# A change to a kernel

A Trainium2 kernel in Tile. Each change is traced through the code before it is run; then its result is given, and at the end why.

## The inputs

From the reference program:

~~~python
kernel_name = 'mk_pixart_seq_d1_seqx_r4_5fe24f'
~~~

The reference program's inputs, by name, type and shape:

~~~text
x: float32 [16, 256, 256]
cond_1024: float32 [16, 256]
ctx_1024: float32 [16, 256, 256]
L0_xcond_W_mod: float32 [256, 1536]
L0_xcond_b_mod: float32 [1536]
L0_xcond_W_qkv: float32 [256, 768]
L0_xcond_b_qkv: float32 [768]
L0_xcond_W_proj: float32 [256, 256]
L0_xcond_b_proj: float32 [256]
L0_xcond_W_qc: float32 [256, 256]
L0_xcond_b_qc: float32 [256]
L0_xcond_W_kvc: float32 [256, 512]
L0_xcond_b_kvc: float32 [512]
L0_xcond_W_cproj: float32 [256, 256]
L0_xcond_b_cproj: float32 [256]
L0_xcond_W_mlp1: float32 [256, 1024]
L0_xcond_b_mlp1: float32 [1024]
L0_xcond_W_mlp2: float32 [1024, 256]
L0_xcond_b_mlp2: float32 [256]
~~~

## The kernel

This version passes the check below. Parts that the changes do not touch are left out, as marked.

~~~python
from collections import defaultdict
from itertools import islice, zip_longest
from contextlib import ExitStack
import concourse.bass as bass
import concourse.tile as tile
from concourse import mybir
from concourse.masks import make_identity
from concourse._compat import with_exitstack
F32 = mybir.dt.float32
F32R = mybir.dt.float32r
AF = mybir.ActivationFunctionType
ALU = mybir.AluOpType
AX = mybir.AxisListType
P = 128
EPS = 1e-6
@with_exitstack
def pixart_block(
    ctx: ExitStack,
    tc: tile.TileContext,
    x, cond, ctxt,
    W_mod, b_mod, W_qkv, W_proj, b_proj, W_qc, W_kvc,
    W_cproj, b_cproj, W_mlp1, W_mlp2, b_mlp2, bias_rows,
    out,
):
    nc = tc.nc
    B, N, H = x.shape
    NH = 16
    HD = H // NH
    SCALE = HD ** -0.5
    NT = N // P
    KC = H // P
    MLP = W_mlp1.shape[1]
    NF = MLP // P
    class InOrder:
        def __init__(self, eng, on):
            self.eng, self.on = eng, on
        def __getattr__(self, op):
            f = getattr(self.eng, op)
            def issue(*a, **k):
                i = f(*a, **k)
                return tc.keep_in_program_order(i) if self.on else i
            return issue
    E_ = {'M': ((-46, -37, -26, -24, -20, -20, -18), (-24, -17, -10, -8, 1, 1, 1), (-3, 1, 4, 7, 9, 9, 9), (8, 11, 13, 15)), 'LN': {'s': 'pool', 'c': 'pool', 'q': 'pool'}, 'ON': (1, 1, 1), 'H': (7, 11, 14, 15), 'AP': 23, 'DV': (1, 2), 'E': (-14, -6, -2, 2), 'HP': (1, 0, 2), 'W1P': [(-9, 2), (-8, 2), (-7, 2), (-6, 2), (-4, 5), (-4, 7), (-3, 1), (-3, 5)], 'W2P': [(-4, 5), (-4, 7), (-3, 2), (-3, 4), (-3, 6), (-3, 7), (-2, 0), (-2, 2), (-2, 4), (-2, 6), (-1, 0)], 'PRE': 'z0qp z0kp load ld2 ld3 rest L0a L0b silu b9 brow turn b2 L0f scale hik lok T0t shift b1 T0h T0l hiq one0a loq hiv bk K0a K0m L1a L1n lov L2a L2b bq K0h K0x K0y L1e K0l K0s Q0a Q0m Q0h Q0x0 Q0y0a T1t Q0l Q0s0 Q0r ldm T1h V0a V0b z1qa T1l bv L2c z1kp L3a L3b L3p L3c K1a K1b', 'SL': {(-1, 0): 'Q1a Q1b K1x K1y K1l K1s', (-1, 1): 'T2t T2h T2p V1a Q1x Q1y Q1l Q1s', (-1, 2): 'V1b rest', (-1, 3): 'rest z2ka', (-1, 4): 'M0 rest one1 ld4', (-1, 5): 'K2a vone', (-1, 6): 'K2m z2qa', (-1, 7): 'cpm2 c1 one2', (0, 0): 'cpm0 rest', (0, 1): 'rest', (0, 4): 'rest', (1, 0): 'rest', (1, 2): 'rest', (1, 4): 'rest'}}
    PE = InOrder(nc.tensor, True)
    ACT, DVE, POOL, SP = (InOrder(e, True) for e in (nc.scalar, nc.vector, nc.gpsimd, nc.sync))
    const = ctx.enter_context(tc.tile_pool(name="const", bufs=1))
    work = ctx.enter_context(tc.tile_pool(name="work", bufs=2))
    dram = ctx.enter_context(tc.tile_pool(name="dram", bufs=2, space=bass.MemoryType.DRAM))
    psum = ctx.enter_context(tc.tile_pool(name="psum", bufs=2, space=bass.MemoryType.PSUM))
    LONG, SHORT = "gen", "tr"
    def ps_gen(name, tag=SHORT):
        return psum.tile([P, 512], F32, tag=tag, name=name, bufs=1 if tag == LONG else 3)
    zw = work.tile([P, 2, 256], F32, tag="R", name="zw", bufs=1)[:, 0]
    DVE.memset(zw, 0.0)
    wz = const.tile([P, P], F32, name="wz")
    DVE.memset(wz, 0.0)
    ident = const.tile([P, P], F32, name="ident")
    make_identity(nc, ident)
    mxs = const.tile([P, 4, 80], F32, name="mxs")
    POOL.memset(mxs, 0.0)
    mxs = [mxs[:, i] for i in range(4)]
    mhalf = const.tile([P, 2], F32, name="mhalf")
    POOL.memset(mhalf, -0.5)
    def gap(pool, n, name):
        pool.tile([P, n // 4], F32, tag=name, name=name, bufs=1)
    APART = 16
    big, qks = [], []
    for i in range(3):
        if i == 2:
            gap(const, 64, "gap_w2")
        t = const.tile([P, 16 * N + APART], F32R, name=f"big{i}")
        big.append(t[:, :16 * N].rearrange("p (s a n) -> p s a n", s=2, n=N))
        qks.append([t[:, c:c + 8 * N].rearrange("p (a n) -> p a n", n=N) for c in (0, 8 * N + APART)])
    vts = [const.tile([P, NT, NH, 32], F32, name=f"v{i}") for i in range(3)]
    wt = const.tile([P, 16 * H + 2 * APART], F32R, name="wself")
    wself = wt[:, :16 * H].rearrange("p (a h) -> p a h", h=H)
    wtok = wt[:, 8 * H + 2 * APART:].rearrange("p (a h) -> p a h", h=H)
    cb = const.tile([P, H], F32, name="cb")
    ones = cb[:8]
    DVE.memset(ones, 1.0)
    sw = work.tile([P, 2, 256], F32, tag="y", name="sw", bufs=1)
# ... lines 82 to 85 left out
    ct_ = work.tile([B, 2, H], F32, tag="qkh", name="c_sb", bufs=3)
# ... lines 87 to 89 left out
    X = {}
    def tok(ap, b):
        return ap[b].rearrange("(t p) h -> p t h", p=P)
    def load_x(b):
        X[b] = work.tile([P, NT, H], F32, tag="x", name=f"x_{b}", bufs=6)
        SP.dma_start(X[b], tok(x, b))
    brow = const.tile([32, P], F32, name="brow")
    def stage(w_ap, c0, name, tag="pt", bufs=5, t=None, q=SP):
        if t is None:
            t = work.tile([P, KC, H], F32, tag=tag, name=name, bufs=bufs)
        q.dma_start(t, w_ap[:, c0:c0 + H].rearrange("(k p) c -> p k c", p=P))
        return t
    def apart(w):
        return w.rearrange("p k (q c) -> p k c q", c=KC)
    def chunks_of(w):
        return w.rearrange("p k (c q) -> p k c q", c=KC)
    def split(hi, lo, src, eng=POOL, hp=0):
        (DVE, POOL, ACT)[E_['HP'][hp]].tensor_copy(hi, src) if E_['HP'][hp] < 2 else ACT.copy(hi, src)
        eng.tensor_tensor(lo, src, hi, ALU.subtract)
    def stage_rows(t, w_ap):
        for i in range(4):
            r = i % 2 * P + i // 2 * 64
            SP.dma_start(t[32 * i:32 * i + 32], w_ap[r:r + 64].rearrange("(g q) c -> q g c", q=32))
    def wtile(name, c):
        return [const.tile([P, KC, c], F32R, name=f"{name}{s}") for s in ("h", "l")]
# ... lines 115 to 118 left out
    cpT = const.tile([P, 12, B], F32, name="cpT")
    bqkv = const.tile([P, 6, B], F32, name="bqkv")
    sc1 = const.tile([P, 2, 2, B], F32, name="sc1")
    bT = const.tile([P, 32], F32, name="bT")
    bP = const.tile([P, 2, 2, KC], F32, name="bP")
    sT = const.tile([P, KC, B], F32, name="sT")
    gd = dram.tile([B, 4, H], F32, name="gd", bufs=1)
    cd = dram.tile([1, H], F32, name="cd", bufs=1)
    st = psum.tile([P, 2, 512], F32, tag="st", name="st", bufs=1)
    sp = psum.tile([P, 2, 512], F32, tag="s", name="s", bufs=1)
    spots = []
    def cols(dst, src, rhs, bias, name, stack=False, more=0.0):
        pst = st[:, len(spots) % 2, 2 * B * len(spots):]
        spots.append(name)
        n = 0
        for w in src:
            for t in range(w.shape[2] // P):
                for k in range(KC):
                    PE.matmul(pst[:, n * B:n * B + P], w[:, k, t::2] if stack else w[:, k, t * P:(t + 1) * P], rhs[:, k],
                              start=(k == 0), stop=(k == KC - 1))
                n += 1
        DVE.scalar_tensor_tensor(dst, pst[:, :n * B].rearrange("p (n b) -> p n b", b=B), more,
                                 bias.unsqueeze(2).to_broadcast([P, n, B]), ALU.add, ALU.add)
    def busy(n, where):
        for _ in range(n):
            PE.matmul(where[:, :P], zw[:, :P], zw[:, :P], start=True, stop=True)
    ts = [work.tile([P, 2, KC, H], F32, tag="pt", name=f"wf{i}", bufs=5) for i in range(3)]
    wm0, wm1, wk, wq, wv = (ts[i // 2][:, i % 2] for i in range(5))
    dummy = const.tile([P, 2], F32, name="dummy")
    def f_load():
        X[0] = work.tile([P, NT, H], F32, tag="x", name="x_0", bufs=6)
        ACT.dma_start(X[0], tok(x, 0))
        for i, r in enumerate((BQKV, BQC)):
            ACT.dma_start(bP[:, i], bias_rows[r:r + 4].rearrange("(s r) (q c) -> (r q) s c", r=2, c=KC))
        stage(W_mod, H, "", t=wm1)
        SP.dma_start(brow, bias_rows)
        stage(W_qkv, H, "", t=wk)
        stage(W_mod, 0, "", t=wm0)
        stage(W_qkv, 0, "", t=wq)
        load_x(1)
        stage(W_qkv, 2 * H, "", t=wv)
    def f_silu():
        ACT.activation(dummy, mhalf, AF.Tanh)
        ACT.activation(th, c_sb, AF.Tanh, scale=0.5)
        DVE.scalar_tensor_tensor(th, th, 1.0, c_sb, ALU.add, ALU.mult)
    def f_turn():
        pst = st[:, 1, 480:]
        for k in range(KC):
            PE.transpose(pst[:, k * B:(k + 1) * B], th[:, k * P:(k + 1) * P], ident[:B, :B])
        for dst in (sw[:, :, :B], sT):
            ACT.mul(dst, pst[:, :KC * B].rearrange("p (k b) -> p k b", k=KC), 0.5)
    def f_brow():
        pst = sp[:, 1, :32]
        PE.transpose(pst[:, :32], brow, ident[:32, :32])
        ACT.copy(bT, pst[:, :32])
    def f_scale():
        cols(sc1[:, 0], [wm1], sw, bT[:, BMOD + 2:BMOD + 4], "scale", more=1.0)
    def f_shift():
        cols(shT[:, :, :B], [wm0], sw, bT[:, BMOD:BMOD + 2], "shift")
    def f_b(i):
        w = (wq, wk, wv)[i]
        cols(bqkv[:, 2 * i:2 * i + 2], [w], shT, bP[:, 0, i] if i < 2 else bT[:, BQKV + 4:BQKV + 6],
             "b" + "qkv"[i], i < 2)
    def f_hi(i):
        src, dst = (wq, wk, wv)[i], (Wq, Wk, Wv)[i][0]
        if i < 2:
            src, dst = apart(src), chunks_of(dst)
        ACT.copy(dst, src)
    def f_lo(i):
        w = (Wq, Wk, Wv)[i]
        if i < 2:
            POOL.tensor_tensor(chunks_of(w[1]), apart((wq, wk)[i]), chunks_of(w[0]), ALU.subtract)
        else:
            POOL.tensor_tensor(w[1], wv, w[0], ALU.subtract)
    def f_mod_load():
        for k, w in ((0, wm0), (2, wm1)):
            stage(W_mod, (3 + k // 2) * H, "", t=w)
    def f_mod(k):
        pst = ps_gen(f"cpm{k}", SHORT)
        for n in range(KC):
            for i in range(KC):
                PE.matmul(pst[:, n * B:(n + 1) * B], (wm0, wm1)[k // 2][:, i, n * P:(n + 1) * P], sT[:, i],
                          start=(i == 0), stop=(i == KC - 1))
        DVE.tensor_tensor(cpT[:, 6 + k:8 + k], pst[:, :KC * B].rearrange("p (n b) -> p n b", b=B),
                          bT[:, BMOD + 6 + k:BMOD + 8 + k].unsqueeze(2).to_broadcast([P, KC, B]), ALU.add)
        if k:
            DVE.tensor_scalar(sc1[:, 1], cpT[:, 8:10], 1.0, None, ALU.add)
    def setup_rest():
        gb = work.tile([B, 2, 2, H], F32, tag="pt", name="gb", bufs=5)
        gA, bb = gb[:, 0], gb[:, 1]
        cs = work.tile([1, 2, H], F32, tag="xg", name="cs")
# ... lines 210 to 213 left out
        SP.dma_start(bc, b_cproj.partition_broadcast(1))
        wcp = stage(W_cproj, 0, "wcp_f", "x1", 6)
        yield
        pst = ps_gen("ps_ga")
# ... lines 218 to 243 left out
        yield
        wqc, wvc = stage(W_qc, 0, "wqc_f", "c", 2), stage(W_kvc, H, "wvc_f", "x1", 6)
        split(chunks_of(Wkc[0]), chunks_of(Wkc[1]), apart(wkc))
        yield
# ... lines 248 to 254 left out
    def layernorm(src, name):
        o = Box()
        def stats():
            o.st = work.tile([P, NT, 6], F32, tag="bnst", bufs=4, name=f"st_{name}")
            for t in range(NT):
                DVE.bn_stats(o.st[:, t], src()[:, t])
        def rstd(power=True):
            o.mv = work.tile([P, NT, 2], F32, tag="bnmv", bufs=4, name=f"mv_{name}")
            for t in range(NT):
                DVE.bn_aggr(o.mv[:, t], o.st[:, t])
            o.rs = work.tile([P, NT], F32, tag="rstd", bufs=4, name=f"rs_{name}")
            if power:
                o.pow()
        def pow():
            POOL.tensor_scalar(o.rs, o.mv[:, :, 1], EPS, None, ALU.add)
            POOL.tensor_tensor(o.rs, o.rs, mhalf, ALU.pow)
        def apply(eng=E_['LN'].get(name[0])):
            o.xn = work.tile([P, NT, H], F32, tag="xn", name=f"xn_{name}", bufs=3)
            for t in range(NT):
                if eng == "act":
                    ACT.activation(o.xn[:, t], src()[:, t], AF.Identity, bias=o.nb[:, t:t + 1],
                                   scale=o.rs[:, t:t + 1])
                else:
                    (DVE if eng == "dve" else POOL).tensor_scalar(
                        o.xn[:, t], src()[:, t], o.mv[:, t, 0:1], o.rs[:, t:t + 1],
                        ALU.subtract, ALU.mult)
        def apply_half(t, eng=POOL):
            if t == 0:
                o.xn = work.tile([P, NT, H], F32, tag="xn", name=f"xn_{name}", bufs=3)
                eng.tensor_scalar(o.xn[:, t], src()[:, t], o.mv[:, t, 0:1], o.rs[:, t:t + 1],
                                   ALU.subtract, ALU.mult)
            else:
                ACT.activation(o.xn[:, t], src()[:, t], AF.Identity, bias=o.nb[:, t:t + 1],
                               scale=o.rs[:, t:t + 1])
        def rstd_bias():
            rstd(False)
            o.nb = work.tile([P, NT], F32, tag="rstd", name=f"nb_{name}", bufs=4)
            DVE.tensor_scalar(o.nb, o.mv[:, :, 0], -1.0, None, ALU.mult)
            pow()
            POOL.tensor_tensor(o.nb, o.nb, o.rs, ALU.mult)
        o.rstd_bias = rstd_bias
        def apply_bias():
            o.nb = work.tile([P, NT], F32, tag="rstd", name=f"nb_{name}", bufs=4)
            DVE.scalar_tensor_tensor(o.nb, o.mv[:, :, 0], -1.0, o.rs, ALU.mult, ALU.mult)
        o.apply_half, o.apply_bias = apply_half, apply_bias
        def stat(t):
            if t == 0:
                o.st = work.tile([P, NT, 6], F32, tag="bnst", bufs=4, name=f"st_{name}")
            DVE.bn_stats(o.st[:, t], src()[:, t])
        o.steps, o.pow, o.stat = [stats, rstd, apply], pow, stat
        return o
    def transposed(src, name, scale=None, pool=False):
        o = Box()
        def place():
            o.ps = ps_gen(f"psT_{name}", SHORT)
        def turn(fs=range(KC)):
            if len(fs) == KC:
                place()
            for f in fs:
                for t in range(NT):
                    PE.transpose(o.ps[:, f * N + t * P:f * N + (t + 1) * P],
                                 src()[:, t, f * P:(f + 1) * P], ident)
        def half(h, behind=None):
            rows = slice(64 * h, 64 * h + 64)
            for f in range(KC):
                for t in range(NT):
                    c = f * N + t * P + 64 * h
                    i = PE.transpose(o.ps[:, c:c + 64], src()[rows, t, f * P:(f + 1) * P], ident[rows, rows])
                    if behind is not None:
                        tc.add_manual_dep(i.ins, behind.ins.name, mybir.DependencyInfo(
                            mybir.DependencyClass.Sync, mybir.DependencyReason.DATA), reason="lanes of one bank")
                        behind = None
                    yield i
        o.half = half
        def high():
            hi = work.tile([P, KC, N], F32R, tag="xTh", name=f"xTh_{name}", bufs=4)
            lo = work.tile([P, KC, N], F32R, tag="xTl", name=f"xTl_{name}", bufs=4)
            o.xT = (hi, lo)
            if scale is None:
                ACT.copy(hi.rearrange("p k n -> p (k n)"), o.ps)
            else:
                for f in range(KC):
                    ACT.activation(hi[:, f], o.ps[:, f * N:(f + 1) * N], AF.Identity, scale=scale[f])
        def low():
            hi, lo = o.xT
            if scale is None:
                DVE.tensor_tensor(lo.rearrange("p k n -> p (k n)"), o.ps,
                                  hi.rearrange("p k n -> p (k n)"), ALU.subtract)
            else:
                for f in range(KC):
                    DVE.scalar_tensor_tensor(lo[:, f], o.ps[:, f * N:(f + 1) * N], scale[f],
                                             hi[:, f], ALU.mult, ALU.subtract)
        def full():
            o.y = work.tile([P, KC, N], F32, tag="y", name=f"y_{name}", bufs=1)
            if scale is None:
                ACT.copy(o.y.rearrange("p k n -> p (k n)"), o.ps)
            else:
                for f in range(KC):
                    ACT.activation(o.y[:, f], o.ps[:, f * N:(f + 1) * N], AF.Identity, scale=scale[f])
        def rest_pool():
            hi, lo = o.xT
            POOL.tensor_tensor(lo, o.y, hi, ALU.subtract)
        def low_pool():
            full()
            rest_pool()
# ... lines 360 to 363 left out
        return o
    def mm3(dst, W, f, xT):
        n = 0
        for k in range(KC):
            for a, b in ((W[0], xT[0]), (W[0], xT[1]), (W[1], xT[0])):
                PE.matmul(dst, a[:, k, f * P:(f + 1) * P], b[:, k],
                          start=(n == 0), stop=(n == 3 * KC - 1))
                n += 1
    def mm3_tok(dst, xT, t, W, kn=KC, start=True, stop=True):
        n = 0
        for k in range(kn):
            for a, b in ((xT[0], W[0]), (xT[0], W[1]), (xT[1], W[0])):
                PE.matmul(dst, a[:, k, t * P:(t + 1) * P], b[:, k],
                          start=(start and n == 0), stop=(stop and n == 3 * kn - 1))
                n += 1
    def lane(o, half):
        rows = slice(half * 64, half * 64 + 64)
        for low in (False, True):
            for f in range(2):
                for k in range(KC):
                    for a, b in (((1, 0),) if low else ((0, 0), (0, 1))):
                        xT, W = o.src.xT, o.W
                        x_, w_ = xT[a][rows, k], W[b][rows, k]
                        if o.tok:
                            x_ = x_[:, f * P:(f + 1) * P]
# ... lines 389 to 393 left out
                        if half and o.behind:
                            tc.add_manual_dep(i.ins, o.behind.ins.name, mybir.DependencyInfo(
# ... lines 396 to 399 left out
    def begin_of(x):
        x.ps, x.fresh, x.behind = ps_gen(f"ps_{x.name}", LONG if x.tok else SHORT), True, None
    def side_by_side(x, y):
        return [lane(o, half) if o else iter(()) for half, o in enumerate((x, y))]
    def lanes(x, y):
        if x:
            begin_of(x)
        return zip_longest(*side_by_side(x, y))
    def uneven(pair, n0=12, n1=12):
        run(zip_longest(*(islice(p, n) for p, n in zip(pair, (n0, n1)))))
    def run(steps, n=12):
        for _ in islice(steps, n):
            pass
    def to_stack(W, src, bias, dst, which, name):
        o = Box()
        lo_row = (2, 1)[which]
        o.W, o.src, o.tok, o.name = W, src, False, name
        def first():
            o.ps = ps_gen(f"ps_{name}", SHORT)
            mm3(o.ps[:, 0:N], W, 0, src.xT)
        def third():
            mm3(o.ps[:, N:], W, 1, src.xT)
        def second():
            third()
            high()
        def high():
            o.hi = work.tile([P, KC, N], F32R, tag="qkh", name=f"h_{name}", bufs=3)
            for f in range(KC):
                i = ACT.activation(o.hi[:, f], o.ps[:, f * N:(f + 1) * N], AF.Identity, bias=bias[f])
                if f == 0:
                    o.copied = i
        def low():
            if name == "k0":
                gap(work, 64, "gap_l")
            o.lo = work.tile([P, KC, N], F32R, tag="qkl", name=f"l_{name}", bufs=3)
            if name == "k0":
                gap(work, 192 + 128, "gap_mx")
            for f in range(KC):
                DVE.scalar_tensor_tensor(o.lo[:, f], o.ps[:, f * N:(f + 1) * N], bias[f], o.hi[:, f],
                                         ALU.add, ALU.subtract)
        def low_pool():
            o.lo = work.tile([P, KC, N], F32R, tag="qkl", name=f"l_{name}", bufs=3)
            y = work.tile([P, KC, N], F32, tag="y", name=f"y_{name}", bufs=1)
            for f in range(KC):
                ACT.activation(y[:, f], o.ps[:, f * N:(f + 1) * N], AF.Identity, bias=bias[f])
            POOL.tensor_tensor(o.lo, y, o.hi, ALU.subtract)
        def send(part, q=SP):
            row = (0, 3 - lo_row, lo_row)[part]
            q.dma_start(dst[row:row + 4 * 31 + 1:4].bitcast(F32), (o.hi if part < 2 else o.lo).bitcast(F32))
        def send_some(part, gs, q=SP):
            row, src = (0, 3 - lo_row, lo_row)[part], o.hi if part < 2 else o.lo
            for g in gs:
                q.dma_start(dst[row:row + 4 * 31 + 1:4, 2 * g:2 * g + 2].bitcast(F32),
                            src[g:g + 4 * 31 + 1:4].bitcast(F32))
        o.send, o.send_some = send, send_some
        def low_shared():
            o.lo = work.tile([P, KC, N], F32R, tag="qkl", name=f"l_{name}", bufs=3)
            DVE.scalar_tensor_tensor(o.lo[:, 0], o.ps[:, 0:N], bias[0], o.hi[:, 0], ALU.add, ALU.subtract)
            y = work.tile([P, KC, N], F32, tag="y", name=f"y_{name}", bufs=1)[:, 1]
            ACT.activation(y, o.ps[:, N:], AF.Identity, bias=bias[1])
            o.y = y
        def low_rest():
            POOL.tensor_tensor(o.lo[:, 1], o.y, o.hi[:, 1], ALU.subtract)
        o.low_shared, o.low_rest = low_shared, low_rest
        o.parts = [first, second, low]
# ... lines 465 to 471 left out
    def to_v(W, src, vt, name):
        o = Box()
        o.W, o.src, o.tok, o.name = W, src, True, f"v_{name}"
        def first():
            o.ps = ps_gen(f"psv_{name}", LONG)
            mm3_tok(o.ps[:, 0:H], src.xT, 0, W)
        def second():
            mm3_tok(o.ps[:, H:], src.xT, 1, W)
            keep()
        def keep():
            ACT.copy(vt[:, :, :, 0:2 * HD:2], o.ps.rearrange("p (t h i) -> p t h i", t=NT, h=NH))
# ... lines 483 to 486 left out
    G = {}
    X2d = dram.tile([B, N, H], F32, name="x2d", bufs=1)
    def load(u):
        if u.kind == "s":
            load_x(u.b)
        else:
            u.ct = work.tile([P, NT, H], F32, tag="c", name=f"c_{u.b}")
            SP.dma_start(u.ct, tok(ctxt, u.b))
    def bc_t(ap):
        return ap.unsqueeze(1).to_broadcast([P, NT, H])
    def build_pre(u):
        b = u.b
        if u.kind == "s":
            ln = layernorm(lambda: X[b], f"s{b}")
            u.ln = [ln]
            T = transposed(lambda: ln.xn, f"s{b}", [sc1[:, 0, f, b:b + 1] for f in range(KC)])
            u.T = [T]
# ... lines 504 to 506 left out
        else:
            lc = layernorm(lambda: u.ct, f"c{b}")
            lx = layernorm(lambda: X1[b], f"q{b}")
            u.ln = [lc, lx]
            Tc = transposed(lambda: lc.xn, f"c{b}", pool=True)
            Tx = transposed(lambda: lx.xn, f"q{b}", pool=True)
            u.T = [Tc, Tx]
            u.K = to_stack(Wkc, Tc, [bP[:, 1, 1, f:f + 1] for f in range(KC)], u.k, 1, f"kc{b}")
            u.Q = to_stack(Wqc, Tx, [bP[:, 1, 0, f:f + 1] for f in range(KC)], u.q, 0, f"qc{b}")
            u.V = to_v(Wvc, Tc, u.v, f"c{b}")
    def build_post(u):
        b, name = u.b, f"{u.kind}{u.b}"
        W = Wp if u.kind == "s" else Wcp
        o = Box()
        def begin():
            if u.kind == "c":
                return
            G[b] = work.tile([P, 2, H], F32, tag="g", name=f"g_{b}", bufs=3)
            SP.dma_start(G[b].rearrange("p a h -> p (a h)"),
                         gd[b, 0:2].rearrange("a h -> (a h)").partition_broadcast(P))
        def gate():
            if u.kind == "c":
                return
            o.xg = work.tile([P, NT, H], F32, tag="xg", name=f"xg_{b}")
            POOL.tensor_tensor(o.xg, X[b], bc_t(G[b][:, 1]), ALU.add)
        def pull_sums(G):
            if G == 0:
                o.U = work.tile([P, KC, N], F32, tag="U", name=f"U_{name}")
                o.S = work.tile([P, 32], F32, tag="S", name=f"S_{name}")
            SP.dma_start(o.S[64 * G:64 * G + 64], u.oT[1:98:32, G])
        def pull_values(G):
            SP.dma_start(o.U[64 * G:64 * G + 64], u.oT[0:P - 1:2, G])
        def pull(G):
            pull_sums(G)
            pull_values(G)
        o.pull_sums, o.pull_values = pull_sums, pull_values
        def recip():
            DVE.reciprocal(o.S, o.S)
        def spread():
            o.rd = dram.tile([2, 4, 2 * N], F32, tag="rd", name=f"rd_{name}")
            SP.dma_start(o.rd, o.S)
        def back():
            o.R = work.tile([P, KC, N], F32, tag="R", name=f"R_{name}", bufs=1)
            SP.dma_start(o.R, o.rd.rearrange("g h n -> (g h) n").unsqueeze(1).to_broadcast([8, HD, 2 * N]))
        def norm(eng=POOL):
            eng.tensor_tensor(o.U, o.U, o.R, ALU.mult)
        aT = Box()
        def high(eng=POOL):
            aT.xT = [work.tile([P, KC, N], F32R, tag=f"xT{c}", name=f"xT{c}_a{name}", bufs=4) for c in "hl"]
            eng.tensor_copy(aT.xT[0], o.U)
        def low(eng=POOL):
            eng.tensor_tensor(aT.xT[1], o.U, aT.xT[0], ALU.subtract)
        def proj(t, tag=LONG):
            if t == 0:
                o.ps = ps_gen(f"psP_{name}", tag)
            mm3_tok(o.ps[:, t * H:(t + 1) * H], aT.xT, t, W)
        def end():
            t1 = work.tile([P, NT, H], F32, tag="t1", name=f"t1_{name}")
            o.t1 = t1
            ACT.copy(t1.rearrange("p t h -> p (t h)"), o.ps)
        def add():
            t1 = o.t1
            if u.kind == "s":
                POOL.tensor_tensor(t1, t1, bc_t(G[b][:, 0]), ALU.mult)
                X1[b] = work.tile([P, NT, H], F32, tag="x1", name=f"x1_{b}", bufs=6)
                POOL.tensor_tensor(X1[b], o.xg, t1, ALU.add)
            else:
                POOL.tensor_tensor(t1, t1, X1[b], ALU.add)
                o.out = t1
        def store():
            if u.kind == "c":
                SP.dma_start(tok(X2d, b), o.out)
        o.W, o.src, o.tok, o.name = W, aT, True, f"P_{name}"
# ... lines 580 to 583 left out
    def heads(g):
        return [(par, 2 * g + j) for j in range(2) for par in range(2)]
    turn_of_s = [0]
    def s_tile(u, g, par, t, bank=None, home=sp):
# ... lines 588 to 598 left out
        mx, a = place_of_max(u, g)
        if alone or apart:
            src = home[bank] if apart else sp[:, bank]
            DVE.tensor_reduce(mx[:, par, a, t], src.rearrange("p (j n) -> p j n", j=2),
# ... lines 603 to 607 left out
    def place_of_max(u, g):
        four = lambda w: w[:, :16].rearrange("p (r a t) -> p r a t", r=2, a=4)
        if u.n == 0 and g < 4:
            return four(mxs[2 + g // 2]), slice(2 * (g % 2), 2 * (g % 2) + 2)
        if g in (1, 2):
            return four(mxs[u.n % 2]), slice(2 * g - 2, 2 * g)
        w = mxs[2 + (u.n - (g == 0)) % 2][:, :16].rearrange("p (i r a t) -> p i r a t", i=2, r=2, a=2)
        return w[:, int(g == 0)], slice(0, 2)
    def m_part(u, hf):
        pst = ps_gen(f"psm_{u.n}_{hf}", SHORT)[:16, :P]
        PE.transpose(pst, mxs[2 + hf][:, :16], ident)
        m_row(pst, (u, 4 * hf, 4))
    def m_half(w, pst, h):
        rows = slice(64 * h, 64 * h + 64)
        return PE.transpose(pst[:w.shape[1], rows], w[rows], ident[rows, rows])
    def m_row(pst, *parts, late=False):
        m = work.tile([16, P], F32R, tag="m", name="m", bufs=1)
        ACT.mul(m[:pst.shape[0]], pst, -1.0)
        row, sends = 0, []
        for u, pair, n in parts:
            sends.append(lambda u=u, pair=pair, n=n, row=row: SP.dma_start(
                u.q[63:P:64, pair:pair + n, :].bitcast(F32), m[row:row + 4 * n].bitcast(F32)))
            row += 4 * n
        for f in sends[:1 if late else 2]:
            f()
        return sends[1:] if late else []
    def t_part(u, pair, par):
        for c in range(NT):
            PE.matmul(st[:, par, c * N:(c + 1) * N],
                      u.k[par * 64:par * 64 + 64, pair, c * P:(c + 1) * P],
                      u.q[par * 64:par * 64 + 64, pair, :], start=True, stop=True)
            if c == 0:
                yield
        yield
    def exp(u, pair):
        u.pt[pair] = work.tile([P, 2, NT, N], F32, tag="pt", name=f"pt_{u.n}_{pair}", bufs=5)
        ACT.activation(u.pt[pair].rearrange("p r c n -> p (r c n)"), st.rearrange("p r n -> p (r n)"),
                       AF.Exp, scale=SCALE)
    later = []
    def exps():
        for f in later:
            f()
        later.clear()
    def in_turn(*pieces):
        for _ in range(2):
            for f in pieces:
                next(f)
    banks = {}
    def bank_of(u, g):
        banks[u.n, g] = ps_gen(f"o_{u.n}_{g}", SHORT)
    def begin_o(u, g):
        if u.at_g != g:
            u.at_g = g
            if (u.n, g) not in banks:
                bank_of(u, g)
            u.po = banks[u.n, g].rearrange("p (g n) -> p g n", g=2)
    def av_part(u, g):
        if g % 2 == 0:
            begin_o(u, g)
        for c in range(NT):
            for h in range(4):
                par, pair = h // 2, 2 * g + h % 2
                PE.matmul(u.po[h * 32:(h + 1) * 32, g % 2], u.v[:, c, par * 8 + pair], u.pt[pair][:, par, c],
                          start=(c == 0), stop=(c == NT - 1), tile_position=(0, h * 32))
        if g == 3:
            o_out(u, 1)
    def o_out(u, half):
        if True:
            if half == 0:
                u.oT = work.tile([P, 2, 2, N], F32, tag="oT", name=f"oT_{u.n}", bufs=1)
            ACT.copy(u.oT[:, half].rearrange("p g n -> p (g n)"), u.po.rearrange("p g n -> p (g n)"))
    AHEAD = 5
    seq = [("s", b) for b in range(AHEAD)]
    for b in range(B):
        if b + AHEAD < B:
            seq.append(("s", b + AHEAD))
        seq.append(("c", b))
    units = []
    for n, (kind, b) in enumerate(seq):
        u = Box()
        u.n, u.kind, u.b = n, kind, b
        u.v = vts[n % 3]
        u.q, u.k = qks[n % 3]
        u.pt = {}
        u.ready, u.at_g = False, None
        units.append(u)
    nu = len(units)
    M = {}
    order = [0] + list(range(2, B)) + [1]
    def mlp_load(b):
        m = M[b] = Box()
        m.h, m.hT = {}, {}
        m.xt = work.tile([P, NT, H], F32, tag="x", name=f"x2_{b}", bufs=6)
        SP.dma_start(m.xt, tok(X2d, b))
        m.ln = layernorm(lambda: m.xt, f"m{b}")
    def mlp_bias(b):
        POOL.tensor_tensor(M[b].xt, M[b].xt, bc_t(cb), ALU.add)
    def mlp_stats(b):
        M[b].ln.steps[0]()
        M[b].ln.steps[1]()
    def mlp_apply(b):
        M[b].ln.steps[2]("pool" if b < 2 else "dve")
    def mlp_residual(b):
        m = M[b]
        m.g = work.tile([P, 2, H], F32, tag="g", name=f"gm_{b}", bufs=3)
        SP.dma_start(m.g.rearrange("p a h -> p (a h)"),
                     gd[b, 2:4].rearrange("a h -> (a h)").partition_broadcast(P))
        m.xg = work.tile([P, NT, H], F32, tag="xg", name=f"xmg_{b}")
        DVE.tensor_tensor(m.xg, m.xt, bc_t(m.g[:, 1]), ALU.add)
    def mlp_T(b):
        m = M[b]
        pst = m.ps = ps_gen(f"psT_m{b}", SHORT if b == 2 else LONG)
        for f in range(KC):
            for t in range(NT):
                PE.transpose(pst[:, f * N + t * P:f * N + (t + 1) * P],
                             m.ln.xn[:, t, f * P:(f + 1) * P], ident)
    def mlp_xT(b, f):
        m = M[b]
        if f == 0:
            m.y = work.tile([P, KC, N], F32, tag="y", name=f"xTf_m{b}", bufs=1)
            m.xT = [work.tile([P, KC, N], F32R, tag=f"xT{c}", name=f"xT{c}_m{b}", bufs=4) for c in "hl"]
        y, (hi, lo), src = m.y, m.xT, m.ps[:, f * N:(f + 1) * N]
        DVE.tensor_scalar(y[:, f], src, sc1[:, 1, f, b:b + 1], cpT[:, 6 + f, b:b + 1], ALU.mult, ALU.add)
        if b not in E_['DV']:
            ACT.activation(hi[:, f], src, AF.Identity, bias=cpT[:, 6 + f, b:b + 1], scale=sc1[:, 1, f, b:b + 1])
        elif f == KC - 1:
            DVE.tensor_copy(hi, y)
        if f == KC - 1:
            (DVE if b else POOL).tensor_tensor(lo, y, hi, ALU.subtract)
    def mlp_x0(b):
        mlp_xT(b, 0)
    def mlp_x1(b):
        mlp_xT(b, 1)
    NCH = NF // 2
    def in_values(i, t):
        return vts[i][:, t].rearrange("p h i -> p (h i)").rearrange("p (j n) -> p j n", j=2)
    def mlp_first(b, c, park=None):
        ph = ps_gen(f"ph_{b}_{c}", SHORT).rearrange("p (j n) -> p j n", j=2)
        for j in range(2):
            mm3(ph[:, j], W1, 2 * c + j, M[b].xT)
        if park is not None:
            if isinstance(park[0], str):
                kept = work.tile([P, 2, N], F32, tag=park[0], name=f"hk_{b}_{c}", bufs=park[1])
            else:
                kept = in_values(*park)
            for j in range(2):
                f = BM1 + 2 * c + j
                if b or c == NCH - 1:
                    DVE.tensor_scalar(kept[:, j], ph[:, j], bT[:, f:f + 1], None, ALU.add)
                else:
                    ACT.activation(kept[:, j], ph[:, j], AF.Identity, bias=bT[:, f:f + 1])
            ph = kept
        M[b].h[c] = ph
    def mlp_ahead(b, c):
        ph = M[b].h.pop(c)
        hf = work.tile([P, 2, N], F32, tag="pt", name=f"hf_{b}_{c}", bufs=5)
        hh, hl = (big[0][:, i, 2 * c:2 * c + 2] for i in range(2))
        ACT.activation(hf, ph, AF.Gelu_apprx_tanh)
        yield
        ACT.activation(hh, ph, AF.Gelu_apprx_tanh)
        POOL.tensor_tensor(hl, hf, hh, ALU.subtract)
        M[b].hT[c] = (hh, hl)
        yield
    def mlp_gelu(b, c):
        if c in M[b].hT:
            return
        ph = M[b].h.pop(c)
        hf = work.tile([P, 2, N], F32, tag="pt", name=f"hf_{b}_{c}", bufs=5)
        hh = work.tile([P, 2, N], F32R, tag="qkh", name=f"hh_{b}_{c}", bufs=3)
        hl = work.tile([P, 2, N], F32R, tag="qkl", name=f"hl_{b}_{c}", bufs=3)
        for dst in (hf, hh):
            if b < 2:
                ACT.activation(dst, ph, AF.Gelu_apprx_tanh)
                continue
            for j in range(2):
                f = BM1 + 2 * c + j
                ACT.activation(dst[:, j], ph[:, j], AF.Gelu_apprx_tanh, bias=bT[:, f:f + 1])
        POOL.tensor_tensor(hl, hf, hh, ALU.subtract)
        M[b].hT[c] = (hh, hl)
    def mlp_second(b, c):
        m = M[b]
        hT = m.hT.pop(c)
        if c == 0:
            m.po = [(sp, st)[order.index(b) % 2][:, t, :H] for t in range(NT)]
        for t in range(NT):
            mm3_tok(m.po[t], hT, t, [W2[0][:, 2 * c:2 * c + 2], W2[1][:, 2 * c:2 * c + 2]],
                    kn=2, start=(c == 0), stop=(c == NCH - 1))
        if c == NCH - 1 and b == order[-1]:
            mlp_last(b)
        elif c == NCH - 1:
            t1 = work.tile([P, NT, H], F32, tag="t1", name=f"mt_{b}")
            for t in range(NT):
                DVE.tensor_tensor(t1[:, t], m.po[t], m.g[:, 0], ALU.mult)
            y = work.tile([P, NT, H], F32, tag="x1", name=f"y_{b}", bufs=6)
            DVE.tensor_tensor(y, m.xg, t1, ALU.add)
            SP.dma_start(tok(out, b), y)
    def mlp_last(b):
        m = M[b]
        t1 = work.tile([P, NT, H], F32, tag="t1", name=f"mt_{b}")
        y = work.tile([P, NT, H], F32, tag="x1", name=f"y_{b}", bufs=6)
        for t in range(NT):
            DVE.tensor_tensor(t1[:, t], m.po[t], m.g[:, 0], ALU.mult)
            DVE.tensor_tensor(y[:, t], m.xg[:, t], t1[:, t], ALU.add)
            SP.dma_start(tok(out, b)[:, t], y[:, t])
    W1P, W2P = E_['W1P'], E_['W2P']
    W1 = [wself[:, 8 * i:8 * i + 8].rearrange("p (k c) h -> p k (c h)", k=KC) for i in range(2)]
    W2 = [big[2][:, 0], big[2][:, 1]]
    def mlp_w1():
        wf = []
        SP.dma_start(cb, cd[0].partition_broadcast(P))
        for j in range(4):
            wf.append(stage(W_mlp1, j * H, f"w1_{j}", "x", 6))
            yield
        for j in range(4):
            c = slice(j * H, (j + 1) * H)
            split(W1[0][:, :, c], W1[1][:, :, c], wf[j], hp=1)
            yield
    def mlp_w2():
        wgm = stage(W_mod, 5 * H, "wgm", "g", 3)
        gB, bb = [work.tile([B, 2, H], F32, tag="c", name=n) for n in ("gB", "bb2")]
        SP.dma_start(bb[:, 0], b_mod[5 * H:6 * H].partition_broadcast(B))
        SP.dma_start(bb[:, 1], b_mlp2.partition_broadcast(B))
        yield
        wf = []
        for j in range(4):
            wf.append(work.tile([P, 2, H], F32, tag="x", name=f"w2_{j}", bufs=6))
            SP.dma_start(wf[j], W_mlp2[j * H:(j + 1) * H].rearrange("(k p) c -> p k c", p=P))
            yield
        pst = ps_gen("ps_gm")
        for k in range(KC):
            PE.matmul(pst[:B, :H], sT[:, k], wgm[:, k], start=(k == 0), stop=(k == KC - 1))
        yield
# ... lines 840 to 848 left out
    at = defaultdict(list)
    w1, w2, rest = mlp_w1(), mlp_w2(), setup_rest()
    u0, u1 = units[:2]
    def one_rows(i, q=SP):
        for par in range(2):
            q.dma_start(qks[i][1][par * 64 + 63:par * 64 + 64].bitcast(F32), ones)
    u2 = units[2]
    word = {}
    for n, v in (("0", u0), ("1", u1), ("2", u2)):
        for c in "KQV":
            o = getattr(v, c)
            for k, f in zip("abc", o.steps):
                word[c + n + k] = f
        for k, f in zip("abc", v.ln[0].steps):
            word["L" + n + k] = f
        word["L" + n + "n"] = v.ln[0].rstd_bias
        word["L" + n + "f"] = lambda v=v: (v.ln[0].apply_bias(), v.ln[0].apply_half(0, DVE), v.ln[0].apply_half(1))
        word["L" + n + "e"] = lambda v=v: v.ln[0].steps[2]("act")
        word["T" + n + "a"] = lambda v=v: (v.T[0].turn(), v.T[0].high())
        word["T" + n + "b"] = v.T[0].low
# ... lines 869 to 903 left out
    u3 = units[3]
    for k, f in zip("abpc", (u3.ln[0].steps[0], lambda: u3.ln[0].steps[1](False), u3.ln[0].pow, u3.ln[0].steps[2])):
        word["L3" + k] = f
    word["ldm"], word["cpm0"], word["cpm2"] = f_mod_load, lambda: f_mod(0), lambda: f_mod(2)
# ... lines 908 to 910 left out
    for n, f in (("load", f_load), ("silu", f_silu), ("turn", f_turn), ("brow", f_brow),
                 ("scale", f_scale), ("shift", f_shift)):
        word[n] = f
    for i in range(3):
        for n, f in (("b", f_b), ("hi", f_hi), ("lo", f_lo)):
            word[n + "qkv"[i]] = lambda f=f, i=i: f(i)
    for w in E_['PRE'].split():
# ... lines 918 to 920 left out
    ACT.on, POOL.on, SP.on = E_['ON']
    at_end = defaultdict(list)
    def end(p, f, *a):
        at_end[p // 16 - 1, p % 16].append(lambda: f(*a))
    for b, ps in enumerate(E_['M']):
        for p, f in zip(ps, (mlp_load, mlp_bias, mlp_stats, mlp_apply, mlp_T, mlp_x0, mlp_x1)):
            end(p, f, b)
    for c, p in enumerate(E_['E']):
        end(p, mlp_first, 0, c, ((2, 0), (2, 1), ("x1", 6), (0, 0))[c])
    for c, p in enumerate(E_['H']):
        end(p, mlp_first, 1, c, (("c", 2), ("x1", 6))[c // 2])
    def unit(n):
        return units[n] if 0 <= n < nu else None
# ... lines 934 to 947 left out
    held = {}
    def after(a, b):
        tc.add_manual_dep(a.ins, b.ins.name, mybir.DependencyInfo(
            mybir.DependencyClass.Sync, mybir.DependencyReason.DATA), reason="lanes of one bank")
    def in_order(*steps):
        for f in steps:
            i = next(f)
        return i
    def halves(T, pair):
        t, (q, v) = T.half(0), pair
        uneven(pair, 4, 4)
        last = in_order(v, t, t, v, t, t)
        mark = SP.nop()
        after(mark, last)
        uneven(pair, 5, 4)
        held["T"] = T.half(1, mark), q
    def spare(n, gate=True):
        p1, _, p3 = (v and v.post for v in map(unit, (n - 1, n - 2, n - 3)))
        if p3 and not p3.added:
            p3.add()
        if p1 and gate:
            p1.gate()
    def beat(n, k):
# ... lines 971 to 1022 left out
        def between():
            if k == 1 and T0:
                uneven(held["QV"], 1, 1)
            if k == 5 and T1:
                uneven(held["KP"], 1, 1)
        visit(n, k, between=between)
        turns = k == 2 and T0 or k == 6 and T1
        if turns:
            t, q = held["T"]
# ... lines 1032 to 1058 left out
        elif k == 1:
# ... lines 1060 to 1075 left out
            if lc:
                lc.ln[0].stat(0)
            if lx:
                if lx.b in (0, B - 1):
                    lx.ln[1].steps[0]()
                lx.ln[1].steps[1]()
                lx.ln[1].steps[2]()
        elif k == 2:
            exps()
# ... lines 1085 to 1088 left out
            if ls:
                ls.ln[0].steps[0]()
            elif prev:
                p1.recip()
                p1.spread()
            if lc:
                lc.ln[0].stat(1)
            if not (q3 and q3.kind == "c"):
                spare(n)
# ... lines 1098 to 1117 left out
            if lx and n == nu - 4:
                lx.T[0].parts[2]()
        elif k == 4:
            exps()
            if alone:
                p2.end()
            if cur:
                av_part(cur, 1)
                if T1 and not alone:
                    o_out(cur, 0)
            if q2:
                if shared and q3.kind == "s":
                    q2.Q.low_shared()
                    q2.Q.low_rest()
                else:
                    q2.Q.low()
                q2.Q.send_low()
            if q3 and q3.kind == "c":
                if n < nu - 4:
                    q3.T[0].rest_pool()
                spare(n, not lc)
        elif k == 5:
            exps()
            if q3 and p2:
                if T1:
                    halves(T1, held["KP"])
                    for f in held.pop("m", ()):
                        f()
                else:
                    uneven(held["KP"], 11, 11)
            else:
                run(lanes(q3 and q3.K, (None if alone else p2) if n else q2.V))
            if cur and (alone or not T1):
                o_out(cur, 0)
            for l_ in (lc, ls):
                if l_:
                    l_.ln[0].steps[1]()
                    l_.ln[0].steps[2]()
                    l_.ready = True
            if prev:
                p1.back()
        elif k == 6:
            exps()
            if lx:
                lx.T[1].high()
            if cur:
                if n < 7:
                    cur.post.begin()
                av_part(cur, 2)
                cur.post.pull(0)
            if q3 and p2:
                q3.vk = lanes(q3.V, q3.K)
                run(q3.vk, 0 if T1 else 1)
            if p3 and not nxt:
                p3.store()
            if lx:
                if lc:
                    p1.gate()
                    if not late:
                        lc.ln[1].steps[0]()
        elif k == 7:
            exps()
            if lx:
                lx.T[1].parts[2]()
            if nxt:
                after(m_half(w, cur.po[:, 1, :P], 1), held["mark"])
            run(q3.vk if q3 and p2 else lanes(q3 and q3.V, q3 and q3.K))
            if nxt:
                m_row(cur.po[rows_, 1, :P], *parts)
                if p3 and n > nu - 5:
                    p3.store()
            if late:
                p2.add()
                p2.added = True
            elif lc and not lx:
                lc.ln[1].steps[0]()
            if n == 0:
                load(unit(5))
            if n == nu - 1:
                p2.add()
                p2.store()
    for n in range(-1, nu):
        ACT.on = E_['ON'][0] or n >= nu - 1
        for k in range(8):
            beat(n, k)
            for f in at[n, k]:
                f()
            if (n - nu, k) in W1P:
                next(w1, None)
            if (n - nu, k) in W2P:
                next(w2, None)
            for q in (2 * k, 2 * k + 1):
                for f in at_end[n - nu, q]:
                    f()
    last = units[-1]
    ACT.activation(dummy, mhalf, AF.Gelu_apprx_tanh)
    av_part(last, 3)
    o, o1 = last.post, units[-2].post
    pst = iter([lambda: o.pull(1), lambda: [f(DVE) for f in (o1.norm, o1.high, o1.low)],
                lambda: (o.recip(), o.spread()), lambda: o1.proj(0, SHORT), lambda: o1.proj(1),
                lambda: (o1.end(), o1.add(), o1.store(), o.back()), lambda: None,
                o.norm, o.high, o.low, lambda: None,
                lambda: o.proj(0, SHORT), lambda: o.proj(1), lambda: (o.end(), o.add(), o.store())])
    chunks = [(b, c) for b in order for c in range(NCH)]
    own = len(chunks) - NCH
    ahead = (f for c in range(NCH) for f in mlp_ahead(1, c))
    mlp_first(*chunks[4])
    mlp_gelu(*chunks[0])
    next(pst)()
    mlp_first(*chunks[5])
    next(pst)()
    for i, (b, c) in enumerate(chunks):
        ACT.on = i < E_['AP']
        if i + 1 < len(chunks):
            mlp_gelu(*chunks[i + 1])
        if c == 0 and 1 < b < B - 1:
            mlp_T(b + 1)
            mlp_x0(b + 1)
            mlp_x1(b + 1)
        if i > 3 and i + 2 < own:
            mlp_first(*chunks[i + 2])
        if i > 0:
            mlp_second(*chunks[i - 1])
        for _, f in zip(range(1), pst):
            f()
        if 7 < i < E_['AP'] and i % 2 == 0:
            next(ahead)
        if c == 0 and 1 < b < B - 2:
            mlp_bias(b + 2)
            mlp_stats(b + 2)
            mlp_apply(b + 2)
        if c == 2 and b != order[-1]:
            mlp_residual(b)
        if c == 3 and b == order[-2]:
            mlp_residual(order[-1])
        if c == 2 and b != 1 and (b or 1) + 3 < B:
            mlp_load((b or 1) + 3)
    mlp_second(*chunks[-1])
_P = 'L0_xcond_'
_INS = ['x', 'cond_1024', 'ctx_1024'] + [_P + n for n in (
    'W_mod', 'b_mod', 'W_qkv', 'W_proj', 'b_proj', 'W_qc', 'W_kvc',
    'W_cproj', 'b_cproj', 'W_mlp1', 'W_mlp2', 'b_mlp2')] + ['bias_rows']
_OUTS = [((16, 256, 256), 'float32')]
def _layout(inputs):
    import numpy as _np
    def heads_inner(a):
        s = a.shape
        return a.reshape(s[:-1] + (s[-1] // 128, 8, 16)).swapaxes(-1, -2).reshape(s)
    a = {n: _np.asarray(v) for n, v in inputs.items()}
    for n, c in (("qkv", 512), ("qc", 256), ("kvc", 256)):
        for k in ("W_", "b_"):
            k = _P + k + n
            a[k] = _np.concatenate([heads_inner(a[k][..., :c]), a[k][..., c:]], axis=-1)
    a["bias_rows"] = _np.concatenate(
        [a[_P + n].reshape(-1, 128) for n in ("b_mod", "b_qkv", "b_qc", "b_kvc", "b_mlp1")])
    return {n: _np.ascontiguousarray(v) for n, v in ((n, a[n]) for n in _INS)}
def kernel(**inputs):
    import numpy as _np
    import concourse.bacc as _bacc
    import concourse.tile as _tile
    from concourse import mybir as _mybir
    from concourse.bass_utils import run_bass_kernel_spmd as _run
    nc = _bacc.Bacc("TRN2", target_bir_lowering=False, num_devices=1)
    arrays, args = {}, []
    for name, a in _layout(inputs).items():
        arrays[f"in_{name}_dram"] = a
        args.append(nc.dram_tensor(f"in_{name}_dram", a.shape, _mybir.dt.from_np(a.dtype), kind="ExternalInput").ap())
    for i, (shape, dtype) in enumerate(_OUTS):
        dt = _mybir.dt.from_np(_np.dtype(dtype))
        args.append(nc.dram_tensor(f"out_{i}_dram", shape, dt, kind="ExternalOutput").ap())
    with _tile.TileContext(nc, schedule_with_timeline_sim=True) as tc:
        pixart_block(tc, *args)
    r = _run(nc, [arrays], core_ids=[0])
    return r.results[0]["out_0_dram"]
~~~

## The check

Each version is built for the chip and then run in the instruction-level simulator with its race detector on. The run must end, and the outputs must be finite and agree with the reference within bounds. A version can fail by a data race, a semaphore race, a deadlock, NaN or inf, wrong values, a read of memory that it has not written, or a refusal by the build. The simulator fills memory that was never written with NaN and refuses most reads of bytes that still belong to an earlier tile. Tile gives a tile its slot at its first write; tiles of one tag take their slots in the order in which the code first writes them, while other ready work may be reordered; a deadlock over slots is found when the kernel is built.

## Change 1, to the kernel above

~~~diff
--- before.py
+++ after.py
@@ -721,6 +721,27 @@
             for t in range(NT):
                 PE.transpose(pst[:, f * N + t * P:f * N + (t + 1) * P],
                              m.ln.xn[:, t, f * P:(f + 1) * P], ident)
+    def mlp_turn(b):
+        m = M[b]
+        z = work.tile([P, KC * N], F32, tag="c", name=f"z_m{b}")
+        m.xt_ = work.tile([P, KC * N], F32, tag="x1", name=f"xt_m{b}", bufs=6)
+        DVE.transpose(z.rearrange("p (f t x) -> p f t x", f=KC, t=NT),
+                      m.ln.xn.rearrange("p t (f x) -> p f t x", f=KC))
+        z = z.rearrange("p (a j c) -> p a j c", a=KC * NT, j=4)
+        to = m.xt_.rearrange("p (a i c) -> p a i c", a=KC * NT, i=4)
+        for i in range(4):
+            for j in range(4):
+                SP.dma_start(to[32 * j:32 * j + 32, :, i], z[32 * i:32 * i + 32, :, j])
+    def mlp_split(b, f):
+        m = M[b]
+        if f == 0:
+            m.y = work.tile([P, KC, N], F32, tag="y", name=f"xTf_m{b}", bufs=1)
+            m.xT = [work.tile([P, KC, N], F32R, tag=f"xT{c}", name=f"xT{c}_m{b}", bufs=4) for c in "hl"]
+        y, (hi, lo), src = m.y, m.xT, m.xt_[:, f * N:(f + 1) * N]
+        for dst in (y, hi):
+            ACT.activation(dst[:, f], src, AF.Identity, bias=cpT[:, 6 + f, b:b + 1], scale=sc1[:, 1, f, b:b + 1])
+        if f == KC - 1:
+            DVE.tensor_tensor(lo, y, hi, ALU.subtract)
     def mlp_xT(b, f):
         m = M[b]
         if f == 0:
@@ -1230,10 +1251,12 @@
         ACT.on = i < E_['AP']
         if i + 1 < len(chunks):
             mlp_gelu(*chunks[i + 1])
+        if i == 0:
+            mlp_turn(3)
+        if c == NCH - 1 and b != 1 and (b or 1) + 2 < B:
+            mlp_split((b or 1) + 2, 0)
         if c == 0 and 1 < b < B - 1:
-            mlp_T(b + 1)
-            mlp_x0(b + 1)
-            mlp_x1(b + 1)
+            mlp_split(b + 1, 1)
         if i > 3 and i + 2 < own:
             mlp_first(*chunks[i + 2])
         if i > 0:
@@ -1246,6 +1269,8 @@
             mlp_bias(b + 2)
             mlp_stats(b + 2)
             mlp_apply(b + 2)
+        if c == 1 and 1 < b < B - 2:
+            mlp_turn(b + 2)
         if c == 2 and b != order[-1]:
             mlp_residual(b)
         if c == 3 and b == order[-2]:
~~~

### Trace

1. Diff, in order.
 - New `mlp_turn(b)`: writes `z_m{b}` (tag "c", pool default 2 slots, [P, 512] F32) by a DVE transpose of `m.ln.xn`. Then 16 SP DMAs go from `z` into `xt_m{b}` (tag "x1", 6 slots).
 - New `mlp_split(b, f)`: ACT writes `y` (tag "y", 1 slot) and `hi` (tag "xTh", 4) from `m.xt_`. At f=1 DVE writes `lo` (tag "xTl", 4).
 - Tail loop: `mlp_turn(3)` at i=0, `mlp_split((b or 1) + 2, 0)` at c=3, and `mlp_split(b + 1, 1)` at c=0 in place of `mlp_T`, `mlp_x0`, `mlp_x1` (a PSUM bank of tag "gen" is dropped there).
 - Tail loop: `mlp_turn(b + 2)` at c=1 for 1<b<14.

2. Constants. H=256, N=256, KC=2, NT=2. `W_mlp1` is staged in four pieces of H columns, so MLP=1024, NF=8, NCH=4. `order` is 0, 2, 3, ..., 15, 1, so chunks[0..3] are b=0, chunks[4..7] are b=2, chunks[8..11] are b=3, and the last four, 60 to 63, are b=1.

3. Layout. Does the block transpose plus DMAs give the full transpose? In 32x32 blocks, z[32i+q, a, j, c] = xn[32i+c, t, 128f+32j+q], with a=(f,t). The DMA puts z[32i.., :, j] into to[32j.., :, i], so to[32j+q, a, i, c] is the value of feature 128f+32j+q for token 128t+32i+c. Its column is 256f+128t+32i+c, exactly what `m.xt_[:, f * N:(f + 1) * N]` expects. All 16 (i, j) pairs are covered, so every byte of `xt_` is written. Each SBUF-side pattern takes its partitions from dim 0 only. Values are sound.

4. Is each sample's chain called in order? For b=3: apply comes at position 15 of the last beat, turn at i=0, split 0 at i=3 (b=0, c=3 gives 1+2=3), split 1 at i=4, and first read by `mlp_first(3, 0)` = chunks[8] at i=6. For b=4: load i=2, apply i=4, turn i=5, split 0 i=7, split 1 i=8, `mlp_first` for chunks[12] at i=10. For b=15: turn at b=13 c=1, split 0 at b=13 c=3, split 1 at b=14 c=0. No sample is missed, and none is called twice.

5. Operands. `y` and `hi` both get scale and bias from `sc1` and `cpT`, [P, 1] each, from SBUF; `lo = y - hi` is all SBUF. The Trainium skill's vector-engine page gives the DVE transpose as independent 32x32 blocks ending in SBUF, which is how it is used. It does not say whether the builder takes a 4-D F32 pattern there; nothing printed shows a refusal.

6. Tag "y", one slot: `y` of m3 is first written at i=3 and last read at i=4. No printed call in the tail takes "y" between; the post pieces use U, R, xT, t1. Closed.

7. Tags xTh and xTl. `xTh` first writes run m1, m2, o1's, m3 (i=3), o's (`pst` index 8, i=6), m4 (i=7). m4 is the fourth after m2, whose last reader is `mlp_first(2, 3)` = chunks[7] at i=5. m3's comparable predecessor m1 was last read at position 15, before the loop. `lo` of o at i=7 comes before `lo` of m4 at i=8. These slots are free in time.

8. Tag "x1", six slots. At i=0 the possible holders are `hk_0_2`, `hk_1_2`, `hk_1_3` and the X1 tiles of the last two units: five, so `xt_m3` is the sixth. `hk_0_2` goes at `mlp_gelu(0, 2)`, i=1. `y_0` is written at i=4, after split 1 has read `xt_m3`. It fits.

9. Tag "c", two slots. Who holds them at i=0? `end(p, mlp_first, 1, c, (("c", 2), ("x1", 6))[c // 2])` with `'H': (7, 11, 14, 15)` gives park ("c", 2) for c=0 and c=1. `mlp_first` then does `kept = work.tile([P, 2, N], F32, tag=park[0], ...)` and sets `M[b].h[c] = ph`. So `hk_1_0` is written at position 7 and `hk_1_1` at position 11 of the last beat. Both slots are taken before the tail loop starts.

10. When are they released? The reader is `mlp_ahead(1, c)`: `ph = M[b].h.pop(c)`, one Gelu into `hf`, a yield, and a second Gelu into `hh`. It is advanced by `if 7 < i < E_['AP'] and i % 2 == 0: next(ahead)`, AP=23. Nexts fall on i=8, 10, 12, ..., 22. `hk_1_0` is last read at i=10 and `hk_1_1` at i=14. `mlp_gelu(1, c)` comes at chunks 60 on and returns early. No earlier reader exists.

11. So `z_m3`, first written at i=0 by the transpose, needs a slot whose earliest release is the ACT Gelu of i=10. Can that Gelu run without `z_m3`? ACT is `InOrder`, with `ACT.on = i < E_['AP']` true for all i up to 22. The ACT queue holds `mlp_split(3, 0)` at i=3, which reads `m.xt_`, filled by DMAs from `z_m3`. It stands before the i=10 Gelu. The chain is: transpose m3 waits for the slot of `hk_1_0`; the slot waits for the Gelu at i=10; that waits behind ACT's split at i=3; the split waits for the DMAs; they wait for the transpose. A closed cycle.

12. Would looser ordering open it? The Gelu of i=8 writes `hf_1_0` in tag "pt", whose first writes follow code order; `hf_3_0` (written by `mlp_gelu(*chunks[8])` at i=7) comes first and needs `mlp_first(3, 0)`, hence xT of m3, hence `z_m3`. The cycle stands through the tag order as well. DVE also keeps program order, so everything behind the transpose on DVE stops.

13. Did the earlier version meet this? Its tail took a "gen" PSUM bank, "y" and xT for m3, never tag "c", so the parked pair could wait until i=14. The new user of "c" is what changes.

14. Weighing. Layout, call order, x1, y and xT tags all hold. The "c" tag has two slots, both filled by parked hidden values of sample 1 that are released only at i=10 and i=14, while `z_m3` must be written for i=3. This depends on no timing and would be met when the build allocates slots, before any simulated value or race. The forecast is a deadlock.

Verdict before the run: it deadlocks (chance of passing: 3 in 100).

### Result

The version deadlocked.

~~~text
DeadlockException: Deadlock detected!
Tile z_m3_10770 (needed by I-10772, InstStreamTranspose from kernel.py::40) is waiting for a slot of tag 'c' of pool 'work' (bufs=2); all of that tag's slots are held by hk_1_0_10583, hk_1_1_10640.
Tile ph_2_3_10941 (needed by I-10942, InstMatmult from kernel.py::40) is waiting for a slot of tag 'tr' of pool 'psum' (bufs=3); all of that tag's slots are held by ph_2_1_10746, ph_2_2_10889, psP_c14_10810.
If the tiles on a line above must be live at the same time, raise bufs= for their tag or give some of them another tag.
  line 1313, in kernel: with _tile.TileContext(nc, schedule_with_timeline_sim=True) as tc:
~~~

## Trying a fix

Steps 9 to 11 found it: z_m3 waits on tag 'c' (bufs=2) held by hk_1_0 and hk_1_1. The 'tr' line follows, as psP_c14 is freed behind the blocked ACT split. z needs an emptied slot; 'oT' (bufs=1) has no printed user after pull(1).

~~~diff
--- before.py
+++ after.py
@@ -724,5 +724,5 @@
     def mlp_turn(b):
         m = M[b]
-        z = work.tile([P, KC * N], F32, tag="c", name=f"z_m{b}")
+        z = work.tile([P, KC * N], F32, tag="oT", name=f"z_m{b}", bufs=1)
         m.xt_ = work.tile([P, KC * N], F32, tag="x1", name=f"xt_m{b}", bufs=6)
         DVE.transpose(z.rearrange("p (f t x) -> p f t x", f=KC, t=NT),
~~~

The last oT tile is read finally by o.pull(1), issued before i=0, and SP reaches it without z_m3, so the transpose gets its slot. The tile needs 2 KiB of a 4 KiB slot, so no space is added. Each later z waits only for the sixteen DMAs of the one before, called at least four steps earlier. Tag 'x1' holds five tiles plus xt_m3. What remains is the untried 4-D transpose and the DMAs' semaphores, a moderate risk. Chance of passing: 77 in 100.

The patched version passed the check.

The run confirms the single-tag move: the build completes, and the race detector and reference bounds are satisfied; the patched version was not run on a chip. The patch cures the fault for the check and keeps the whole change. It gives up the second slot, so each turn's transpose waits for the previous turn's DMAs to leave `z`. The 4-D transpose and the DMAs' semaphores, named as risks in the forecast, raised no objection.

## Why change 1 failed

The rule comes from the stated slot rule and the message: a first write waits until a slot of its tag is released, and no queue that keeps program order may place the releasing read behind work that needs the new tile. The passing kernel parks the same two values on tag "c", but its printed tail writes nothing new there, so their late release in `mlp_ahead` held nothing up.

On a chip. The build stops while the instructions are being ordered, so no program exists and nothing reaches a chip.

The trace in hindsight. Steps 9 to 11 decided it. The "last beat" of steps 4 and 9 should read the last unit: `end` puts position p at `at_end[p // 16 - 1, p % 16]`, two positions to each of the unit's eight beats, so positions 7, 11 and 15 fall in beats k=3, 5 and 7. All are still before the tail loop, so the argument is unchanged.

Step 7 does not bear out "m3's comparable predecessor m1": in its own list m1, m2, o1's, m3, the tile of m3 is the third after m1, and with four slots m1 would be the counterpart of o's. Which tile comes four before m3 rests on left-out lines, where other first writes of the tag may stand. Nothing followed from it.

Step 12's "pt" argument is sound, but the message does not report that tag, and the "tr" line was not foreseen. Step 8's placement of `xt_m3` on "x1" is kept by the patched version and met no deadlock. The transpose of step 5 is kept too, so the builder accepts its pattern, and the outputs agree with the layout of step 3.

To carry over. When a change adds a tile to a shared pool tag, list which tiles hold its slots at the new first write, find the instruction that releases one, and check that neither an in-order queue nor the first-write order of another tag places it behind work that depends on the new tile, directly or through other tiles.
